# First full version of the fused graph-attention, residual and layer-norm kernel: hand-synchronised five-engine pipeline with split float32r matmuls

A Trainium2 kernel in raw Bass, reviewed for correctness before it was run.

## The reference

~~~python
import numpy as np
import jax
import jax.numpy as jnp
def _softmax(x, axis=-1):
    return jax.nn.softmax(x, axis=axis)
def _gelu(x):
    return jax.nn.gelu(x, approximate=True)
def _silu(x):
    return jax.nn.silu(x)
def _sigmoid(x):
    return jax.nn.sigmoid(x)
def _layernorm(x, axis=-1, eps=1e-05):
    m = jnp.mean(x, axis=axis, keepdims=True)
    v = jnp.var(x, axis=axis, keepdims=True)
    return (x - m) / jnp.sqrt(v + eps)
def _scatter_add(tgt, idx, src, axis=0):
    return tgt.at[idx].add(src)
def _segment_sum(src, seg, n):
    return jax.ops.segment_sum(src, seg, n)
kernel_name = 'mk_adj_resnorm_d1_adj_r2_2dc59d'
def setup_inputs(seed: int=0):
    np.random.seed(seed)
    _w = jnp.asarray
    def _rec_inputs():
        import jax
        import jax.numpy as jnp
        _gk = jax.random.key(seed)
        x = 0.0002141 + 1 * jax.random.normal(jax.random.fold_in(_gk, 1), (128, 64, 384), jnp.float32)
        _a = jax.random.bernoulli(jax.random.fold_in(_gk, 2), 0.125, (128, 64, 64))
        _a = jnp.logical_or(_a, jnp.eye(64, dtype=bool))
        adj = _a.astype(jnp.int32)
        return (x, adj)
    x, adj = _rec_inputs()
    def _L0_gnn_setup():
        import jax, jax.numpy as jnp
        import numpy as np
        B, S, HID, DEP, DS, NTYPES = (8, 128, 384, 64, 384, 45)
        NEG = -1000000000.0
        key = jax.random.key(seed)
        ks = jax.random.split(key, 10)
        sc = lambda fan_in: 1.0 / np.sqrt(fan_in)
        return {'h': jax.random.normal(ks[0], (B, S, HID), dtype=jnp.float32), 'dep_type_matrix': jax.random.randint(ks[1], (B, S, S), 0, NTYPES), 'dep_emb_table': jax.random.normal(ks[2], (NTYPES, DEP), dtype=jnp.float32), 'W1_w': jax.random.normal(ks[3], (HID + DEP, DS), dtype=jnp.float32) * sc(HID + DEP), 'W1_b': jnp.zeros((DS,), dtype=jnp.float32), 'W2_w': jax.random.normal(ks[4], (HID + DEP, DS), dtype=jnp.float32) * sc(HID + DEP), 'W2_b': jnp.zeros((DS,), dtype=jnp.float32), 'gcn_w': jax.random.normal(ks[5], (HID, HID), dtype=jnp.float32) * sc(HID), 'gcn_b': jnp.zeros((HID,), dtype=jnp.float32), 'Wo_w': jax.random.normal(ks[6], (DS, HID), dtype=jnp.float32) * sc(DS), 'Wo_b': jnp.zeros((HID,), dtype=jnp.float32)}
    _L0_gnn_all = _L0_gnn_setup()
    _L0_gnn_in = {k: v for k, v in _L0_gnn_all.items() if k in ('dep_emb_table', 'W1_w', 'W1_b', 'W2_w', 'W2_b', 'gcn_w', 'gcn_b', 'Wo_w', 'Wo_b')}
    del _L0_gnn_all
    return {'x': x, 'adj': adj, 'L0_gnn_dep_emb_table': _L0_gnn_in['dep_emb_table'], 'L0_gnn_W1_w': _L0_gnn_in['W1_w'], 'L0_gnn_W1_b': _L0_gnn_in['W1_b'], 'L0_gnn_W2_w': _L0_gnn_in['W2_w'], 'L0_gnn_W2_b': _L0_gnn_in['W2_b'], 'L0_gnn_gcn_w': _L0_gnn_in['gcn_w'], 'L0_gnn_gcn_b': _L0_gnn_in['gcn_b'], 'L0_gnn_Wo_w': _L0_gnn_in['Wo_w'], 'L0_gnn_Wo_b': _L0_gnn_in['Wo_b']}
def reference(x, adj, L0_gnn_dep_emb_table, L0_gnn_W1_w, L0_gnn_W1_b, L0_gnn_W2_w, L0_gnn_W2_b, L0_gnn_gcn_w, L0_gnn_gcn_b, L0_gnn_Wo_w, L0_gnn_Wo_b):
    import jax
    import jax.numpy as jnp
    def _L0_gnn_ref(h, dep_type_matrix, dep_emb_table, W1_w, W1_b, W2_w, W2_b, gcn_w, gcn_b, Wo_w, Wo_b):
        import jax, jax.numpy as jnp
        import numpy as np
        B, S, HID, DEP, DS, NTYPES = (8, 128, 384, 64, 384, 45)
        NEG = -1000000000.0
        adj = dep_type_matrix != 0
        dep_emb = dep_emb_table[dep_type_matrix]
        hi_t = jnp.einsum('bid,de->bie', h, W1_w[:HID])[:, :, None, :] + jnp.einsum('bijd,de->bije', dep_emb, W1_w[HID:]) + W1_b
        hj_t = jnp.einsum('bjd,de->bje', h, W2_w[:HID])[:, None, :, :] + jnp.einsum('bijd,de->bije', dep_emb, W2_w[HID:]) + W2_b
        relevance = jnp.sum(hi_t * hj_t, axis=-1)
        masked = jnp.where(adj, relevance, NEG)
        A = jax.nn.softmax(masked, axis=2)
        h_syn = h
        for _ in range(1):
            aggregated = jnp.einsum('bij,bjd->bid', A, h_syn)
            h_syn = jax.nn.relu(aggregated @ gcn_w + gcn_b)
        return h_syn @ Wo_w + Wo_b
    x = _layernorm(x + _L0_gnn_ref(x, adj, L0_gnn_dep_emb_table, L0_gnn_W1_w, L0_gnn_W1_b, L0_gnn_W2_w, L0_gnn_W2_b, L0_gnn_gcn_w, L0_gnn_gcn_b, L0_gnn_Wo_w, L0_gnn_Wo_b), axis=-1)
    return x
_drawn_inputs = setup_inputs
def setup_inputs(seed=0):
    import zlib
    import numpy as np
    out = dict(_drawn_inputs(seed))
    spreads = {'L0_gnn_W1_b': (0.0, 0.1),
     'L0_gnn_W2_b': (0.0, 0.1),
     'L0_gnn_gcn_b': (0.0, 0.1),
     'L0_gnn_Wo_b': (0.0, 0.1)}
    factors = {}
    for name, (base, spread) in spreads.items():
        noise = np.random.default_rng([zlib.crc32(name.encode()), seed]).standard_normal(out[name].shape)
        drawn = base * np.exp(spread * noise) if base else spread * noise
        out[name] = jnp.asarray(drawn.astype(out[name].dtype))
    for name, factor in factors.items():
        out[name] = (out[name] * factor).astype(out[name].dtype)
    return out
~~~

## The kernel

A first version; none has passed the check yet.

The kernel folds the two projections of the relevance score into one matrix M = W1·W2ᵀ plus bias columns, so that each step of 512 tokens needs only x·M, a product with xᵀ, and a masked softmax. Matmul operands are split into a float32r high part and a low part, and three products restore near-fp32 accuracy. Sixteen steps run as a software pipeline over five engines: scores for step s, graph convolution and output projection for step s-1, normalisation for step s-2. Manual semaphores share the eight PSUM banks among G, V, Y, S, the x transposes, O and the attention transposes.

~~~python
from contextlib import ExitStack
import concourse.bass as bass
from concourse import mybir
ALU = mybir.AluOpType
ACT = mybir.ActivationFunctionType
F32 = mybir.dt.float32
F32R = mybir.dt.float32r
I32 = mybir.dt.int32
AX_X = mybir.AxisListType.X
P = 128
NEG = -1000000000.0
EPS = 1e-05
def build(nc, x, adj, emb, W1, b1, W2, b2, gcn_w, gcn_b, Wo, bo, out):
    GRAPHS, NODES, HID = x.shape
    PAIRS = GRAPHS * NODES // P
    QN = 4
    STEPS = PAIRS // QN
    TOK = QN * P
    KC = HID // P
    DEP = emb.shape[1]
    YW = HID + 2
    x_t = x.rearrange("g n h -> (g n) h").rearrange("(t q p) h -> t p q h", q=QN, p=P)
    out_t = out.rearrange("g n h -> (g n) h").rearrange("(t q p) h -> t p q h", q=QN, p=P)
    adj_t = adj.rearrange("g i j -> (g i) j").rearrange("(t q p) j -> t p q j", q=QN, p=P)
    with ExitStack() as ctx:
        def sb(name, shape, dt=F32):
            return ctx.enter_context(nc.sbuf_tensor(name, shape, dt))
        def sem(name):
            return ctx.enter_context(nc.semaphore(name))
        x_in = [sb(f"x_in{b}", [P, QN, HID]) for b in range(2)]
        adj_in = [sb(f"adj_in{b}", [P, QN, NODES], I32) for b in range(2)]
        xb = [sb(f"xb{b}", [P, QN, HID]) for b in range(2)]
        keep = [sb(f"keep{b}", [P, QN, NODES]) for b in range(2)]
        fill = [sb(f"fill{b}", [P, QN, NODES]) for b in range(2)]
        xT_h, xT_l = (sb(n, [P, KC, TOK], F32R) for n in ("xT_h", "xT_l"))
        g_h, g_l = (sb(n, [P, KC, TOK], F32R) for n in ("g_h", "g_l"))
        y_h, y_l = (sb(n, [P, QN, YW], F32R) for n in ("y_h", "y_l"))
        aT_h, aT_l = (sb(n, [P, TOK], F32R) for n in ("aT_h", "aT_l"))
        h_h, h_l = (sb(n, [P, KC, TOK], F32R) for n in ("h_h", "h_l"))
        h = sb("h", [P, KC, TOK])
        row_d = sb("row_d", [P, QN])
        sc = sb("sc", [P, QN, NODES])
        ex = sb("ex", [P, QN, NODES])
        row_max = sb("row_max", [P, QN])
        row_sum = sb("row_sum", [P, QN])
        row_inv = sb("row_inv", [P, QN])
        att = sb("att", [P, TOK])
        res = sb("res", [P, QN, HID])
        total = sb("total", [P, QN])
        neg_mean = sb("neg_mean", [P, QN])
        squares = sb("squares", [P, QN])
        var = sb("var", [P, QN])
        rstd = sb("rstd", [P, QN])
        junk = sb("junk", [P, HID])
        out_sb = [sb(f"out_sb{b}", [P, QN, HID]) for b in range(2)]
        w1, w2, wg, wo = (sb(n, [P, KC, HID]) for n in ("w1", "w2", "wg", "wo"))
        w1d, w2d = (sb(n, [DEP, HID]) for n in ("w1d", "w2d"))
        w1T, w2T = (sb(n, [P, KC, HID]) for n in ("w1T", "w2T"))
        emb1 = sb("emb1", [DEP, 1])
        bias_rows = sb("bias_rows", [3 * KC, P])
        bias_cols = sb("bias_cols", [P, 3 * KC])
        b1c, b2c, gbc = (bias_cols[:, n * KC:(n + 1) * KC] for n in range(3))
        b1p, b2p, cc, wc = (sb(n, [P, KC]) for n in ("b1p", "b2p", "cc", "wc"))
        b1w = sb("b1w", [P, KC, P])
        beta = sb("beta", [P, 1])
        bo_b = sb("bo_b", [P, HID])
        m_h, m_l = (sb(n, [P, KC, HID], F32R) for n in ("m_h", "m_l"))
        wy_h, wy_l = (sb(n, [P, KC, YW], F32R) for n in ("wy_h", "wy_l"))
        wo_h, wo_l = (sb(n, [P, KC, HID], F32R) for n in ("wo_h", "wo_l"))
        ident = sb("ident", [P, P])
        half = sb("half", [P, QN])
        bank = [ctx.enter_context(nc.psum_tensor(f"bank{i}", [P, 512], F32)) for i in range(8)]
        G_BANK, V_BANK, Y_BANK, S_BANK, T_BANK, O_BANK, A_BANK = [0, 1, 2], [3, 4, 5], [6, 7, 0, 1], 2, [3, 4, 5], [0, 1, 6, 7], 2
        x_loaded = [sem(f"x_loaded{b}") for b in range(2)]
        adj_loaded = [sem(f"adj_loaded{b}") for b in range(2)]
        stored = [sem(f"stored{b}") for b in range(2)]
        w12_loaded, wg_loaded, wo_loaded, small_loaded, bo_loaded = (
            sem(n) for n in ("w12_loaded", "wg_loaded", "wo_loaded", "small_loaded", "bo_loaded"))
        ident_zero, ident_ready, half_ready, att_zero = (
            sem(n) for n in ("ident_zero", "ident_ready", "half_ready", "att_zero"))
        wT_ready, wT_copied, bp_ready, bp_added, b1w_ready = (
            sem(n) for n in ("wT_ready", "wT_copied", "bp_ready", "bp_added", "b1w_ready"))
        m_ready, m_rounded, cols_ready, cols_copied = (
            sem(n) for n in ("m_ready", "m_rounded", "cols_ready", "cols_copied"))
        w_rounded, w_split = (sem(n) for n in ("w_rounded", "w_split"))
        xT_ready, xT_rounded, xT_split = (sem(n) for n in ("xT_ready", "xT_rounded", "xT_split"))
        g_ready, g_rounded, g_split = (sem(n) for n in ("g_ready", "g_rounded", "g_split"))
        y_ready, y_rounded, y_split = (sem(n) for n in ("y_ready", "y_rounded", "y_split"))
        aT_ready, aT_rounded, aT_split = (sem(n) for n in ("aT_ready", "aT_rounded", "aT_split"))
        v_ready, h_stored, h_rounded, h_split = (sem(n) for n in ("v_ready", "h_stored", "h_rounded", "h_split"))
        s_ready, sc_chain, ex_ready, soft_chain, att_ready = (
            sem(n) for n in ("s_ready", "sc_chain", "ex_ready", "soft_chain", "att_ready"))
        o_ready, res_ready, mean_ready, squares_ready, var_ready, rstd_ready, out_ready = (
            sem(n) for n in ("o_ready", "res_ready", "mean_ready", "squares_ready", "var_ready", "rstd_ready", "out_ready"))
        mask_chain, mask_ready, xb_ready = (sem(n) for n in ("mask_chain", "mask_ready", "xb_ready"))
        def steps(eng, step):
            step(0, 0, 0)
            step(1, 0, 1)
            with eng.Fori(1, STEPS // 2 - 1) as i:
                step(2 * i, i, 2)
                step(2 * i + 1, i, 3)
            for s in range(STEPS - 2, STEPS + 2):
                step(s, s // 2, s)
        block = ctx.enter_context(nc.Block())
        @block.sync
        def _(sp):
            sp.dma_start(x_in[0][:], x_t[0]).then_inc(x_loaded[0], 16)
            for w, t in ((W1, w1), (W2, w2)):
                sp.dma_start(t[:], w[0:HID, :].rearrange("(c p) n -> p c n", p=P)).then_inc(w12_loaded, 16)
            sp.dma_start(adj_in[0][:], adj_t[0]).then_inc(adj_loaded[0], 16)
            sp.dma_start(wg[:], gcn_w.rearrange("(c p) n -> p c n", p=P)).then_inc(wg_loaded, 16)
            sp.dma_start(wo[:], Wo.rearrange("(c p) n -> p c n", p=P)).then_inc(wo_loaded, 16)
            sp.dma_start(x_in[1][:], x_t[1]).then_inc(x_loaded[1], 16)
            sp.dma_start(adj_in[1][:], adj_t[1]).then_inc(adj_loaded[1], 16)
            def step(s, k, r):
                b = r % 2
                if r + 2 < STEPS:
                    sp.wait_ge(xT_ready, KC * (s + 1))
                    sp.wait_ge(xb_ready, s + 1)
                    sp.dma_start(x_in[b][:], x_t[s + 2]).then_inc(x_loaded[b], 16)
                    sp.wait_ge(mask_ready, s + 1)
                    sp.dma_start(adj_in[b][:], adj_t[s + 2]).then_inc(adj_loaded[b], 16)
                if 2 <= r:
                    sp.wait_ge(out_ready, QN * (s - 1))
                    sp.dma_start(out_t[s - 2], out_sb[b][:]).then_inc(stored[b], 16)
            steps(sp, step)
            for b in range(2):
                sp.wait_ge(stored[b], 16 * (STEPS // 2))
        @block.gpsimd
        def _(pool):
            nc.gpsimd.memset(ident[:], 0.0).then_inc(ident_zero, 1)
            pool.wait_ge(ident_zero, 1)
            nc.gpsimd.affine_select(out=ident[:], in_=ident[:], compare_op=ALU.not_equal, fill=1.0, base=0,
                                    pattern=[[-1, P]], channel_multiplier=1).then_inc(ident_ready, 1)
            nc.gpsimd.memset(half[:], -0.5).then_inc(half_ready, 1)
            def mask(s, k, r):
                b = r % 2
                pool.wait_ge(adj_loaded[b], 16 * (k + 1))
                if r >= 2:
                    pool.wait_ge(sc_chain, 6 * (s - 1))
                nc.gpsimd.tensor_scalar(keep[b][:], adj_in[b][:], 1.0, None, ALU.min).then_inc(mask_chain, 1)
                pool.wait_ge(mask_chain, s + 1)
                nc.gpsimd.tensor_scalar(fill[b][:], keep[b][:], -1.0, -NEG, ALU.add, ALU.mult).then_inc(mask_ready, 1)
            mask(0, 0, 0)
            pool.wait_ge(bo_loaded, 16)
            def step(s, k, r):
                b = r % 2
                if 2 <= r:
                    if r == 2:
                        pool.wait_ge(half_ready, 1)
                    pool.wait_ge(var_ready, s - 1)
                    nc.gpsimd.tensor_tensor(rstd[:], var[:], half[:], ALU.pow).then_inc(rstd_ready, 1)
                if r + 1 < STEPS:
                    if b == 0:
                        mask(s + 1, k, r + 1)
                    else:
                        mask(s + 1, k + 1, r + 1)
                if r < STEPS:
                    pool.wait_ge(x_loaded[b], 16 * (k + 1))
                    if r >= 2:
                        pool.wait_ge(res_ready, QN * (s - 1))
                    nc.gpsimd.tensor_tensor(xb[b][:], x_in[b][:],
                                            bo_b[:].unsqueeze(1).broadcast_to([P, QN, HID]),
                                            ALU.add).then_inc(xb_ready, 1)
                if 1 <= r <= STEPS:
                    for m in range(KC):
                        pool.wait_ge(h_rounded, KC * (s - 1) + m + 1)
                        nc.gpsimd.tensor_tensor(h_l[:, m, :], h[:, m, :], h_h[:, m, :].bitcast(F32),
                                                ALU.subtract).then_inc(h_split, 1)
            steps(pool, step)
        @block.scalar
        def _(act):
            for n, v in enumerate((b1, b2, gcn_b)):
                act.dma_start(bias_rows[n * KC:(n + 1) * KC, :], v.rearrange("(c p) -> c p", p=P)).then_inc(small_loaded, 16)
            act.dma_start(w1d[:], W1[HID:HID + DEP, :]).then_inc(small_loaded, 16)
            act.dma_start(w2d[:], W2[HID:HID + DEP, :]).then_inc(small_loaded, 16)
            act.dma_start(emb1[:], emb[1:2, :].rearrange("a d -> d a")).then_inc(small_loaded, 16)
            act.dma_start(bo_b[:], bo.rearrange("(a d) -> a d", a=1).broadcast_to([P, HID])).then_inc(bo_loaded, 16)
            def round_xT(s):
                for c in range(KC):
                    act.wait_ge(xT_ready, KC * s + c + 1)
                    nc.scalar.activation(xT_h[:, c, :], bank[T_BANK[c]][:], ACT.Copy).then_inc(xT_rounded, 1)
            for e in range(KC):
                act.wait_ge(wT_ready, KC + e + 1)
                nc.scalar.activation(w2T[:, e, :], bank[3 + e][:, 0:HID], ACT.Copy).then_inc(wT_copied, 1)
            act.wait_ge(wg_loaded, 16)
            nc.scalar.activation(wy_h[:, :, 0:HID], wg[:], ACT.Copy).then_inc(w_rounded, 1)
            act.wait_ge(wo_loaded, 16)
            nc.scalar.activation(wo_h[:], wo[:], ACT.Copy).then_inc(w_rounded, 1)
            for c in range(KC):
                act.wait_ge(m_ready, c + 1)
                nc.scalar.activation(m_h[:, c, :], bank[c][:, 0:HID], ACT.Copy).then_inc(m_rounded, 1)
            act.wait_ge(cols_copied, 3)
            nc.scalar.activation(wy_h[:, :, HID], wc[:], ACT.Copy).then_inc(w_rounded, 1)
            nc.scalar.activation(wy_h[:, :, HID + 1], wc[:], ACT.Copy, scale=0.0).then_inc(w_rounded, 1)
            round_xT(0)
            def step(s, k, r):
                if 1 <= r <= STEPS:
                    act.wait_ge(aT_ready, s)
                    nc.scalar.activation(aT_h[:], bank[A_BANK][:], ACT.Copy).then_inc(aT_rounded, 1)
                if r < STEPS:
                    for m in range(KC):
                        act.wait_ge(g_ready, KC * s + m + 1)
                        nc.scalar.activation(g_h[:, m, :], bank[G_BANK[m]][:], ACT.Identity,
                                             bias=cc[:, m:m + 1]).then_inc(g_rounded, 1)
                if 1 <= r <= STEPS:
                    for m in range(KC):
                        act.wait_ge(v_ready, KC * (s - 1) + m + 1)
                        if r >= 2:
                            act.wait_ge(h_split, KC * (s - 2) + m + 1)
                        nc.scalar.activation(h[:, m, :], bank[V_BANK[m]][:], ACT.Relu,
                                             bias=gbc[:, m:m + 1]).then_inc(h_stored, 1)
                if r < STEPS:
                    for q in range(QN):
                        act.wait_ge(y_ready, QN * s + q + 1)
                        nc.scalar.activation(y_h[:, q, :], bank[Y_BANK[q]][:, 0:YW], ACT.Copy).then_inc(y_rounded, 1)
                if r + 1 < STEPS:
                    round_xT(s + 1)
                if r < STEPS:
                    act.wait_ge(sc_chain, 6 * (s + 1))
                    nc.scalar.activation(ex[:], sc[:], ACT.Exp).then_inc(ex_ready, 1)
                if 1 <= r <= STEPS:
                    for q in range(QN):
                        act.wait_ge(mean_ready, QN * (s - 1) + q + 1)
                        nc.scalar.activation(junk[:], res[:, q, :], ACT.Square, bias=neg_mean[:, q:q + 1],
                                             accum_out=squares[:, q:q + 1]).then_inc(squares_ready, 1)
            steps(act, step)
        @block.vector
        def _(dve):
            nc.vector.memset(att[:], 0.0).then_inc(att_zero, 1)
            def split_xT(s):
                for c in range(KC):
                    dve.wait_ge(xT_rounded, KC * s + c + 1)
                    nc.vector.tensor_tensor(xT_l[:, c, :], bank[T_BANK[c]][:], xT_h[:, c, :].bitcast(F32),
                                            ALU.subtract).then_inc(xT_split, 1)
            for e in range(KC):
                dve.wait_ge(wT_ready, e + 1)
                nc.vector.tensor_copy(w1T[:, e, :], bank[e][:, 0:HID]).then_inc(wT_copied, 1)
            dve.wait_ge(bp_ready, 2)
            nc.vector.tensor_copy(bias_cols[:], bank[7][:, 0:3 * KC]).then_inc(bp_added, 1)
            dve.wait_ge(bp_added, 1)
            nc.vector.tensor_tensor(b1p[:], bank[6][:, 0:KC], b1c, ALU.add).then_inc(bp_added, 1)
            nc.vector.tensor_tensor(b2p[:], bank[6][:, KC:2 * KC], b2c, ALU.add).then_inc(bp_added, 1)
            dve.wait_ge(bp_added, 3)
            nc.vector.tensor_copy(b1w[:], b1p[:].unsqueeze(2).broadcast_to([P, KC, P])).then_inc(b1w_ready, 1)
            dve.wait_ge(w_rounded, 1)
            nc.vector.tensor_tensor(wy_l[:, :, 0:HID], wg[:], wy_h[:, :, 0:HID].bitcast(F32),
                                    ALU.subtract).then_inc(w_split, 1)
            for c in range(KC):
                dve.wait_ge(m_rounded, c + 1)
                nc.vector.tensor_tensor(m_l[:, c, :], bank[c][:, 0:HID], m_h[:, c, :].bitcast(F32),
                                        ALU.subtract).then_inc(w_split, 1)
            dve.wait_ge(cols_ready, 1)
            nc.vector.tensor_copy(cc[:], bank[7][:, 0:KC]).then_inc(cols_copied, 1)
            nc.vector.tensor_copy(wc[:], bank[7][:, KC:2 * KC]).then_inc(cols_copied, 1)
            nc.vector.tensor_copy(beta[:], bank[7][:, 2 * KC:2 * KC + 1]).then_inc(cols_copied, 1)
            split_xT(0)
            dve.wait_ge(w_rounded, 4)
            nc.vector.tensor_tensor(wo_l[:], wo[:], wo_h[:].bitcast(F32), ALU.subtract).then_inc(w_split, 1)
            nc.vector.tensor_tensor(wy_l[:, :, HID], wc[:], wy_h[:, :, HID].bitcast(F32),
                                    ALU.subtract).then_inc(w_split, 1)
            nc.vector.tensor_copy(wy_l[:, :, HID + 1], wy_h[:, :, HID + 1].bitcast(F32)).then_inc(w_split, 1)
            def step(s, k, r):
                b = r % 2
                has_main, has_prev, has_norm = r < STEPS, 1 <= r <= STEPS, 2 <= r
                if has_prev:
                    dve.wait_ge(aT_rounded, s)
                    nc.vector.tensor_tensor(aT_l[:], bank[A_BANK][:], aT_h[:].bitcast(F32),
                                            ALU.subtract).then_inc(aT_split, 1)
                if has_norm:
                    dve.wait_ge(squares_ready, QN * (s - 1))
                    nc.vector.tensor_scalar(var[:], squares[:], 1.0 / HID, EPS, ALU.mult, ALU.add).then_inc(var_ready, 1)
                if has_main:
                    for m in range(KC):
                        dve.wait_ge(g_rounded, KC * s + m + 1)
                        nc.vector.scalar_tensor_tensor(out=g_l[:, m, :], in0=bank[G_BANK[m]][:], scalar=cc[:, m:m + 1],
                                                       in1=g_h[:, m, :].bitcast(F32), op0=ALU.add,
                                                       op1=ALU.subtract).then_inc(g_split, 1)
                if has_norm:
                    dve.wait_ge(rstd_ready, s - 1)
                    dve.wait_ge(stored[b], 16 * (k - 1))
                    for q in range(QN):
                        nc.vector.tensor_scalar(out_sb[b][:, q, :], res[:, q, :], neg_mean[:, q:q + 1],
                                                rstd[:, q:q + 1], ALU.add, ALU.mult).then_inc(out_ready, 1)
                if has_prev:
                    for m in range(KC):
                        dve.wait_ge(h_stored, KC * (s - 1) + m + 1)
                        nc.vector.tensor_copy(h_h[:, m, :], h[:, m, :]).then_inc(h_rounded, 1)
                if has_main:
                    for q in range(QN):
                        dve.wait_ge(y_rounded, QN * s + q + 1)
                        nc.vector.tensor_tensor(y_l[:, q, :], bank[Y_BANK[q]][:, 0:YW], y_h[:, q, :].bitcast(F32),
                                                ALU.subtract).then_inc(y_split, 1)
                    dve.wait_ge(y_split, QN * (s + 1))
                    nc.vector.scalar_tensor_tensor(out=row_d[:], in0=y_h[:, :, HID].bitcast(F32), scalar=beta[:, 0:1],
                                                   in1=y_l[:, :, HID].bitcast(F32), op0=ALU.add,
                                                   op1=ALU.add).then_inc(soft_chain, 1)
                    dve.wait_ge(soft_chain, 3 * s + 1)
                    dve.wait_ge(s_ready, s + 1)
                    blocks = bank[S_BANK][:].rearrange("p (q j) -> p q j", q=QN)
                    for g in range(2):
                        a = slice(g * NODES, (g + 1) * NODES)
                        nc.vector.tensor_tensor(sc[a, :, :], blocks[a, :, a],
                                                row_d[a, :].unsqueeze(2).broadcast_to([NODES, QN, NODES]),
                                                ALU.add).then_inc(sc_chain, 1)
                    dve.wait_ge(sc_chain, 6 * s + 2)
                    dve.wait_ge(mask_ready, s + 1)
                    nc.vector.tensor_tensor(sc[:], sc[:], keep[b][:], ALU.mult).then_inc(sc_chain, 1)
                    dve.wait_ge(sc_chain, 6 * s + 3)
                    nc.vector.tensor_tensor(sc[:], sc[:], fill[b][:], ALU.add).then_inc(sc_chain, 1)
                    dve.wait_ge(sc_chain, 6 * s + 4)
                    nc.vector.tensor_reduce(row_max[:], sc[:], AX_X, ALU.max).then_inc(sc_chain, 1)
                    dve.wait_ge(sc_chain, 6 * s + 5)
                    nc.vector.tensor_tensor(sc[:], sc[:], row_max[:].unsqueeze(2).broadcast_to([P, QN, NODES]),
                                            ALU.subtract).then_inc(sc_chain, 1)
                if r + 1 < STEPS:
                    split_xT(s + 1)
                def residual(q):
                    dve.wait_ge(o_ready, QN * (s - 1) + q + 1)
                    if q == 0:
                        dve.wait_ge(xb_ready, s)
                    nc.vector.tensor_tensor_reduce(out=res[:, q, :], in0=bank[O_BANK[q]][:, 0:HID],
                                                   in1=xb[1 - b][:, q, :], scale=1.0, scalar=0.0, op0=ALU.add,
                                                   op1=ALU.add, accum_out=total[:, q:q + 1]).then_inc(res_ready, 1)
                def mean(q):
                    dve.wait_ge(res_ready, QN * (s - 1) + q + 1)
                    nc.vector.tensor_scalar(neg_mean[:, q:q + 1], total[:, q:q + 1], -1.0 / HID, None,
                                            ALU.mult).then_inc(mean_ready, 1)
                if has_prev:
                    residual(0)
                    mean(0)
                if has_main:
                    dve.wait_ge(ex_ready, s + 1)
                    nc.vector.tensor_reduce(row_sum[:], ex[:], AX_X, ALU.add).then_inc(soft_chain, 1)
                    dve.wait_ge(soft_chain, 3 * s + 2)
                    nc.vector.reciprocal(row_inv[:], row_sum[:]).then_inc(soft_chain, 1)
                    dve.wait_ge(soft_chain, 3 * s + 3)
                    if r == 0:
                        dve.wait_ge(att_zero, 1)
                    att_b = att[:].rearrange("p (q j) -> p q j", q=QN)
                    for g in range(2):
                        a = slice(g * NODES, (g + 1) * NODES)
                        nc.vector.tensor_tensor(att_b[a, :, a], ex[a, :, :],
                                                row_inv[a, :].unsqueeze(2).broadcast_to([NODES, QN, NODES]),
                                                ALU.mult).then_inc(att_ready, 1)
                if has_prev:
                    for q in range(1, QN):
                        residual(q)
                        mean(q)
            steps(dve, step)
        @block.tensor
        def _(pe):
            def transpose_x(s, k, r):
                b = r % 2
                pe.wait_ge(x_loaded[b], 16 * (k + 1))
                for c in range(KC):
                    if r >= 2:
                        pe.wait_ge(h_stored, KC * (s - 2) + c + 1)
                    for q in range(QN):
                        last = nc.tensor.transpose(bank[T_BANK[c]][:, q * P:(q + 1) * P],
                                                   x_in[b][:, q, c * P:(c + 1) * P], ident[:])
                    last.then_inc(xT_ready, 1)
            def product(out_ap, terms):
                n = 3 * len(terms)
                i = 0
                for (l_h, l_l), (r_h, r_l) in terms:
                    for lt, rt in ((l_h, r_h), (l_h, r_l), (l_l, r_h)):
                        last = nc.tensor.matmul(out_ap, lt, rt, start=(i == 0), stop=(i == n - 1))
                        i += 1
                return last
            pe.wait_ge(ident_ready, 1)
            pe.wait_ge(w12_loaded, 32)
            for n, w in enumerate((w1, w2)):
                for e in range(KC):
                    for c in range(KC):
                        last = nc.tensor.transpose(bank[3 * n + e][:, c * P:(c + 1) * P],
                                                   w[:, c, e * P:(e + 1) * P], ident[:])
                    last.then_inc(wT_ready, 1)
            pe.wait_ge(small_loaded, 16 * 6)
            for n, w in enumerate((w1d, w2d)):
                for e in range(KC):
                    last = nc.tensor.matmul(bank[6][:, n * KC + e:n * KC + e + 1], w[:, e * P:(e + 1) * P],
                                            emb1[:], start=True, stop=True)
            last.then_inc(bp_ready, 1)
            nc.tensor.transpose(bank[7][:, 0:3 * KC], bias_rows[:], ident[0:3 * KC, 0:3 * KC]).then_inc(bp_ready, 1)
            pe.wait_ge(wT_copied, 2 * KC)
            for c in range(KC):
                for e in range(KC):
                    last = nc.tensor.matmul(bank[c][:, 0:HID], w1T[:, e, c * P:(c + 1) * P], w2T[:, e, :],
                                            start=(e == 0), stop=(e == KC - 1))
                last.then_inc(m_ready, 1)
            pe.wait_ge(bp_added, 3)
            pe.wait_ge(b1w_ready, 1)
            for n, (w, v) in enumerate(((w2T, b1p), (w1T, b2p))):
                for c in range(KC):
                    for e in range(KC):
                        nc.tensor.matmul(bank[7][:, n * KC + c:n * KC + c + 1], w[:, e, c * P:(c + 1) * P],
                                         v[:, e:e + 1], start=(e == 0), stop=(e == KC - 1))
            for e in range(KC):
                last = nc.tensor.matmul(bank[7][:, 2 * KC:2 * KC + 1], b1w[:, e, :], b2p[:, e:e + 1],
                                        start=(e == 0), stop=(e == KC - 1))
            last.then_inc(cols_ready, 1)
            transpose_x(0, 0, 0)
            def step(s, k, r):
                b = r % 2
                has_main, has_prev = r < STEPS, 1 <= r <= STEPS
                if has_main:
                    pe.wait_ge(xT_split, KC * (s + 1))
                    if r == 0:
                        pe.wait_ge(w_split, 4)
                    for m in range(KC):
                        if r >= 2 and m < 2:
                            pe.wait_ge(res_ready, QN * (s - 2) + m + 1)
                        if r >= 1 and m == 2:
                            pe.wait_ge(aT_split, s)
                        ms = slice(m * P, (m + 1) * P)
                        product(bank[G_BANK[m]][:], [((m_h[:, c, ms], m_l[:, c, ms]), (xT_h[:, c, :], xT_l[:, c, :]))
                                                     for c in range(KC)]).then_inc(g_ready, 1)
                if has_prev:
                    pe.wait_ge(aT_split, s)
                    if r == 1:
                        pe.wait_ge(y_split, QN)
                    for m in range(KC):
                        ms = slice(m * P, (m + 1) * P)
                        for q in range(QN):
                            qs = slice(q * P, (q + 1) * P)
                            last = product(bank[V_BANK[m]][:, qs], [((y_h[:, q, ms], y_l[:, q, ms]),
                                                                     (aT_h[:, qs], aT_l[:, qs]))])
                        last.then_inc(v_ready, 1)
                if has_main:
                    if r == 0:
                        pe.wait_ge(w_split, 7)
                    for q in range(QN):
                        if q < 2:
                            if r >= 2:
                                pe.wait_ge(res_ready, QN * (s - 2) + q + 3)
                        else:
                            pe.wait_ge(g_split, KC * s + q - 1)
                        qs = slice(q * P, (q + 1) * P)
                        product(bank[Y_BANK[q]][:, 0:YW], [((xT_h[:, c, qs], xT_l[:, c, qs]), (wy_h[:, c, :], wy_l[:, c, :]))
                                                           for c in range(KC)]).then_inc(y_ready, 1)
                    pe.wait_ge(g_split, KC * (s + 1))
                    for q in range(QN):
                        qs = slice(q * P, (q + 1) * P)
                        last = product(bank[S_BANK][:, qs], [((g_h[:, c, qs], g_l[:, c, qs]), (xT_h[:, c, qs], xT_l[:, c, qs]))
                                                             for c in range(KC)])
                    last.then_inc(s_ready, 1)
                if r + 1 < STEPS:
                    transpose_x(s + 1, k + b, r + 1)
                if has_prev:
                    pe.wait_ge(h_split, KC * s)
                    for q in range(QN):
                        if has_main and q < 2:
                            pe.wait_ge(y_split, QN * s + q + 3)
                        if not has_main:
                            pe.wait_ge(res_ready, QN * (s - 2) + q + 1)
                        qs = slice(q * P, (q + 1) * P)
                        product(bank[O_BANK[q]][:, 0:HID], [((h_h[:, c, qs], h_l[:, c, qs]), (wo_h[:, c, :], wo_l[:, c, :]))
                                                            for c in range(KC)]).then_inc(o_ready, 1)
                if has_main:
                    pe.wait_ge(att_ready, 2 * (s + 1))
                    for q in range(QN):
                        qs = slice(q * P, (q + 1) * P)
                        last = nc.tensor.transpose(bank[A_BANK][:, qs], att[:, qs], ident[:])
                    last.then_inc(aT_ready, 1)
            steps(pe, step)
_INS = ['x', 'adj', 'L0_gnn_dep_emb_table', 'L0_gnn_W1_w', 'L0_gnn_W1_b', 'L0_gnn_W2_w', 'L0_gnn_W2_b',
        'L0_gnn_gcn_w', 'L0_gnn_gcn_b', 'L0_gnn_Wo_w', 'L0_gnn_Wo_b']
_OUTS = [((128, 64, 384), 'float32')]
def kernel(**inputs):
    import numpy as _np
    import concourse.bacc as _bacc
    from concourse import mybir as _mybir
    from concourse.bass_utils import run_bass_kernel_spmd as _run
    nc = _bacc.Bacc("TRN2", target_bir_lowering=False, num_devices=1)
    arrays, args = {}, []
    for name in _INS:
        a = _np.ascontiguousarray(inputs[name])
        arrays[f"in_{name}_dram"] = a
        args.append(nc.dram_tensor(f"in_{name}_dram", a.shape, _mybir.dt.from_np(a.dtype), kind="ExternalInput").ap())
    for i, (shape, dtype) in enumerate(_OUTS):
        dt = _mybir.dt.from_np(_np.dtype(dtype))
        args.append(nc.dram_tensor(f"out_{i}_dram", shape, dt, kind="ExternalOutput").ap())
    build(nc, *args)
    r = _run(nc, [arrays], core_ids=[0])
    got = tuple(r.results[0][f"out_{i}_dram"] for i in range(len(_OUTS)))
    return got[0]
~~~

## The check

The check is the build for the chip, then a run in the instruction-level simulator with its race detector on. The run must end, and the outputs must be finite and agree with the reference within bounds. The ways it can end:

A. it passes
B. a data race: two accesses to the same memory (SBUF, PSUM or DRAM) that nothing orders, a PSUM bank conflict among them
C. a semaphore race: a wait that different increments can meet, or an increment or clear that is not ordered with a wait and can change what the wait sees
D. deadlock or hang: instructions wait on each other for ever, whether the build finds the cycle, the simulator stops, or the run times out
E. NaN or inf turns up in an output or on the way
F. wrong values: finite, but they differ from the reference by more than the check allows
G. a read of memory that was never written or still holds another tile's data, or an access out of bounds
H. the build refuses the kernel: no space, an operand or instruction that the hardware rules do not allow, or a check of the builder such as low-precision accumulation
I. the chip stops the program with an error

## The review, before the run

**Trip structure.** `eng.Fori(1, STEPS // 2 - 1)` gives i = 1..6, so steps 2..13. Steps 0, 1 and 14..17 are unrolled. Loads stop at x(15), and stores run at steps 2..17, eight per parity, which matches `16 * (STEPS // 2)`.

**PSUM banks.** The Trainium skill's PSUM page makes any two engines on one bank and quadrant a collision, reads included. Each bank was therefore followed through a step.
- Banks 0 and 1: G(s) waits `res_ready, QN * (s - 2) + m + 1`, the residual of O q=0,1 from step s-1. Y q=2,3 waits `g_split, KC * s + q - 1`. O q=0,1 waits `y_split, QN * s + q + 3`. At r=1, where G has no `res_ready` wait, PE has already waited `att_ready` 2, which follows all y splits.
- Bank 2: G m=2 waits `aT_split, s`. S waits `g_split, KC * (s + 1)`. The attention transpose waits `att_ready`, issued after S is read.
- Banks 3–5: `transpose_x` waits `h_stored` for the V chunk it overwrites. V(s) follows the `xT_split` wait at the top of the step.
- Banks 6 and 7: Y q=0,1 waits `res_ready … + q + 3`. O q=2,3 is covered by the `y_split` wait reaching QN·s+4.
- ScalarE rounds before VectorE splits each bank (`xT_rounded`, `g_rounded`, `y_rounded`, `aT_rounded`), so the two reads never overlap.
- Step 16 uses the `not has_main` wait on `res_ready`.

Accumulation groups within a bank are opened one after another, each complete before the next start flag. No partial sum loses its written bits.

**SBUF reuse.**
- `xT_h/l`, `g_h/l`, `y_h/l`, `aT_h/l` and `h_h/l` are rewritten only after a PE signal that follows their last matmul reader.
- `h` waits `h_split` from the previous step.
- `xb[b]` waits `res_ready, QN * (s - 1)`.
- `keep` and `fill` wait `sc_chain, 6 * (s - 1)`.
- `out_sb[b]` waits `stored[b], 16 * (k - 1)`: 0 at s=2, 112 at s=16, equal to the earlier stores.
- `x_in[b]` waits both of its readers.

**Same-engine dependencies.** The skill's VectorE page says program order does not protect a read after a write. `sc`, `row_max`, `row_sum`, `row_inv`, `total` and `y_l` all have waits. `wc`, `cc` and `beta` are covered through ScalarE's `cols_copied` wait and its later signals. `junk` is only overwritten in order by ScalarE.

**Counts.** `sc_chain` advances 6 per step and `soft_chain` 3. `w_split` reaches 4, then 7. `wT_copied` takes three increments from each of two engines and is awaited at the full 6. Shared DMA semaphores are awaited at their totals, 32 and 96.

**Deadlock.** In step order, DVE's `aT_l` needs PE's previous transpose. `g_l` needs G, which needs `xT_split`, earlier residuals and `aT_split`. O needs `y_split` and Pool's `h_split`. Pool's preceding mask and `xb` work needs only step s-1 results and loads. No cycle was found, and the prologue and drain also close.

**Mathematics.** M, `cc`, `wc` and `beta` match the expanded score for type 1, the only unmasked type. Masked entries become -1e9, and the diagonal keeps every row alive. `att` is zeroed off-block before the first transpose. Variance is population variance plus eps. Column HID+1 of both `wy` parts is written as zero.

**Space.** About 176 KB of SBUF per partition, all eight PSUM banks and 57 semaphores. Pool never touches PSUM, and no VectorE instruction has two PSUM inputs.

**Least trusted.** Builder acceptance: Pool's `ALU.pow` in `tensor_tensor`, Pool writing float32r `h_l`, `tensor_tensor_reduce`, and many register-valued waits inside `Fori`. Next is whether float32r writes round as the split assumes. If they do not, the low parts vanish and the scores, with a spread near 20, lose accuracy.

A 0.61, B 0.08, C 0.03, D 0.04, E 0.02, F 0.07, G 0.03, H 0.11, I 0.01

Forecast: A

## The result

The version failed with a data race.

~~~text
RaceCondition: Single-core race (core 0)
WRITE(junk) without proper synchronization with prior op WRITE(junk) which is Activation instruction #47, but this WRITE is only synchronized with Activation instructions through #46.
Prior Instruction I-383 : ACT Activation wait:S[mean_ready]>=1 out=[dt.float32@junk_set:[[384, 128], [1, 384]], dt.float32@squares_set:[[4, 128], [1, 1]]] in=[dt.float32@res_set:[[1536, 128], [1, 384]], dt.float32@neg_mean_set:[[4, 128], [1, 1]], 1, 0] func=ActivationFunctionType.Square  update:S[squares_ready]++1
Current Instruction I-385 : ACT Activation wait:S[mean_ready]>=2 out=[dt.float32@junk_set:[[384, 128], [1, 384]], dt.float32@squares_set+1:[[4, 128], [1, 1]]] in=[dt.float32@res_set+384:[[1536, 128], [1, 384]], dt.float32@neg_mean_set+1:[[4, 128], [1, 1]], 1, 0] func=ActivationFunctionType.Square  update:S[squares_ready]++1
~~~

## The repair

A later version passed the same check. Against the failing version:

~~~diff
--- before.py
+++ after.py
@@ -51,7 +51,7 @@
         squares = sb("squares", [P, QN])
         var = sb("var", [P, QN])
         rstd = sb("rstd", [P, QN])
-        junk = sb("junk", [P, HID])
+        junk = sb("junk", [P, 2, HID])
         out_sb = [sb(f"out_sb{b}", [P, QN, HID]) for b in range(2)]
         w1, w2, wg, wo = (sb(n, [P, KC, HID]) for n in ("w1", "w2", "wg", "wo"))
         w1d, w2d = (sb(n, [DEP, HID]) for n in ("w1d", "w2d"))
@@ -133,15 +133,6 @@
             nc.gpsimd.affine_select(out=ident[:], in_=ident[:], compare_op=ALU.not_equal, fill=1.0, base=0,
                                     pattern=[[-1, P]], channel_multiplier=1).then_inc(ident_ready, 1)
             nc.gpsimd.memset(half[:], -0.5).then_inc(half_ready, 1)
-            def mask(s, k, r):
-                b = r % 2
-                pool.wait_ge(adj_loaded[b], 16 * (k + 1))
-                if r >= 2:
-                    pool.wait_ge(sc_chain, 6 * (s - 1))
-                nc.gpsimd.tensor_scalar(keep[b][:], adj_in[b][:], 1.0, None, ALU.min).then_inc(mask_chain, 1)
-                pool.wait_ge(mask_chain, s + 1)
-                nc.gpsimd.tensor_scalar(fill[b][:], keep[b][:], -1.0, -NEG, ALU.add, ALU.mult).then_inc(mask_ready, 1)
-            mask(0, 0, 0)
             pool.wait_ge(bo_loaded, 16)
             def step(s, k, r):
                 b = r % 2
@@ -150,11 +141,6 @@
                         pool.wait_ge(half_ready, 1)
                     pool.wait_ge(var_ready, s - 1)
                     nc.gpsimd.tensor_tensor(rstd[:], var[:], half[:], ALU.pow).then_inc(rstd_ready, 1)
-                if r + 1 < STEPS:
-                    if b == 0:
-                        mask(s + 1, k, r + 1)
-                    else:
-                        mask(s + 1, k + 1, r + 1)
                 if r < STEPS:
                     pool.wait_ge(x_loaded[b], 16 * (k + 1))
                     if r >= 2:
@@ -222,7 +208,9 @@
                 if 1 <= r <= STEPS:
                     for q in range(QN):
                         act.wait_ge(mean_ready, QN * (s - 1) + q + 1)
-                        nc.scalar.activation(junk[:], res[:, q, :], ACT.Square, bias=neg_mean[:, q:q + 1],
+                        if r >= 2 or q >= 2:
+                            act.wait_ge(squares_ready, QN * (s - 1) + q - 1)
+                        nc.scalar.activation(junk[:, q % 2, :], res[:, q, :], ACT.Square, bias=neg_mean[:, q:q + 1],
                                              accum_out=squares[:, q:q + 1]).then_inc(squares_ready, 1)
             steps(act, step)
         @block.vector
@@ -233,6 +221,12 @@
                     dve.wait_ge(xT_rounded, KC * s + c + 1)
                     nc.vector.tensor_tensor(xT_l[:, c, :], bank[T_BANK[c]][:], xT_h[:, c, :].bitcast(F32),
                                             ALU.subtract).then_inc(xT_split, 1)
+            def mask(s, k, r):
+                b = r % 2
+                dve.wait_ge(adj_loaded[b], 16 * (k + 1))
+                nc.vector.tensor_scalar(keep[b][:], adj_in[b][:], 1.0, None, ALU.min).then_inc(mask_chain, 1)
+                dve.wait_ge(mask_chain, s + 1)
+                nc.vector.tensor_scalar(fill[b][:], keep[b][:], -1.0, -NEG, ALU.add, ALU.mult).then_inc(mask_ready, 1)
             for e in range(KC):
                 dve.wait_ge(wT_ready, e + 1)
                 nc.vector.tensor_copy(w1T[:, e, :], bank[e][:, 0:HID]).then_inc(wT_copied, 1)
@@ -276,6 +270,8 @@
                         nc.vector.scalar_tensor_tensor(out=g_l[:, m, :], in0=bank[G_BANK[m]][:], scalar=cc[:, m:m + 1],
                                                        in1=g_h[:, m, :].bitcast(F32), op0=ALU.add,
                                                        op1=ALU.subtract).then_inc(g_split, 1)
+                if has_main:
+                    mask(s, k, r)
                 if has_norm:
                     dve.wait_ge(rstd_ready, s - 1)
                     dve.wait_ge(stored[b], 16 * (k - 1))
@@ -319,9 +315,9 @@
                     dve.wait_ge(o_ready, QN * (s - 1) + q + 1)
                     if q == 0:
                         dve.wait_ge(xb_ready, s)
-                    nc.vector.tensor_tensor_reduce(out=res[:, q, :], in0=bank[O_BANK[q]][:, 0:HID],
-                                                   in1=xb[1 - b][:, q, :], scale=1.0, scalar=0.0, op0=ALU.add,
-                                                   op1=ALU.add, accum_out=total[:, q:q + 1]).then_inc(res_ready, 1)
+                    nc.vector.scalar_tensor_tensor(out=res[:, q, :], in0=bank[O_BANK[q]][:, 0:HID], scalar=1.0,
+                                                   in1=xb[1 - b][:, q, :], op0=ALU.mult, op1=ALU.add,
+                                                   accum_out=total[:, q:q + 1]).then_inc(res_ready, 1)
                 def mean(q):
                     dve.wait_ge(res_ready, QN * (s - 1) + q + 1)
                     nc.vector.tensor_scalar(neg_mean[:, q:q + 1], total[:, q:q + 1], -1.0 / HID, None,
~~~

## Which parts matter

Each of these was run through the same check:

- only the part of the repair at lines 54 to 54 (from `junk = sb("junk", [P, HID])`) of the failing version: was refused by the build ("AssertionError: activation free size mismatch: AP[0] has 768 elements per partition, AP[1] has 384 elements per partition /   line 171, in build: @block.scalar /   line 227, in _: steps(act, step)")
- only the part of the repair at lines 153 to 157 (from `if r + 1 < STEPS:`) of the failing version: deadlocked ("DeadlockException: Deadlock detected! / simulate(): machine quiescent with 30 timeline(s) still parked — deadlock: /   core 0 I-1603: parked on DeviceAcquire { device: Engine { engine: PE, component: WAIT_STAGE }, role: OTHER, parts: DeviceParts { mask: 65535, mode: 0 } }")
- only the part of the repair at lines 225 to 225 (from `nc.scalar.activation(junk[:], res[:, q, :], ACT.Square, bias=neg_mean[`) of the failing version: was refused by the build ("IndexError: too many indices for AP: access pattern is 2-dimensional, but 3 were indexed /   line 171, in build: @block.scalar /   line 229, in _: steps(act, step)")
- the repair without its part at lines 54 to 54 (from `junk = sb("junk", [P, HID])`) of the failing version: was refused by the build ("IndexError: too many indices for AP: access pattern is 2-dimensional, but 3 were indexed /   line 157, in build: @block.scalar /   line 215, in _: steps(act, step)")
- the repair without its part at lines 136 to 144 (from `def mask(s, k, r):`) of the failing version: failed with a data race ("RaceCondition: Single-core race (core 0) / READ(adj_in0) without proper synchronization with prior op WRITE(adj_in0) that updates adj_loaded0 to 32, but this READ only waited on adj_loaded0 >= 16. The prior op is SDMA packets on HWDGE queue of SP (qSPDynamicHW) engines 0,1,2,3,4,5,6,7,8,9,10,11,12,13,14,15 (#9 on engine 0). / Prior Instruction I-64 :  SP DMACopy wait:S[mask_ready]>=1 out=[dt.int32@adj_in0_set:[[256, 128], [64, 4], [1, 64]]] in=[dt.int32@in_adj_dram_set+65536:[[64, 128], [8192, 4], [1, 64]]] queue=qSPDynamicHW mode=Copy oob_is_err=True cc")
- the repair without its part at lines 225 to 225 (from `nc.scalar.activation(junk[:], res[:, q, :], ACT.Square, bias=neg_mean[`) of the failing version: was refused by the build ("AssertionError: activation free size mismatch: AP[0] has 768 elements per partition, AP[1] has 384 elements per partition /   line 157, in build: @block.scalar /   line 213, in _: steps(act, step)")

## Why

**The fault.** In `step` of the scalar block, four Square activations run per step, and all four write the same scratch tile:

`nc.scalar.activation(junk[:], res[:, q, :], ACT.Square, bias=neg_mean[:, q:q + 1], accum_out=squares[:, q:q + 1])`

The only wait in front of each is `act.wait_ge(mean_ready, QN * (s - 1) + q + 1)`. `mean_ready` is raised on VectorE by `mean(q)`, which waits for `res_ready`, itself raised by VectorE's `residual(q)`. Within a step, nothing in that chain depends on the previous Square having finished. Each Square raises `squares_ready`, but ScalarE never waits on it. VectorE does, only at the head of the next step, before `var`.

**The message.** At s = 1 the waits are 1, 2, 3, 4. I-383 waits `mean_ready` >= 1, so it is q = 0. I-385 waits >= 2, so it is q = 1. Their `squares` columns differ, while `junk` is the same [128, 384] region in both.

"Only synchronized … through #46" also fits. Between `mean(0)` and `mean(1)`, VectorE waits `ex_ready, s + 1`. `mean_ready` 2 therefore proves that the Exp just before the first Square has finished. By the code, 39 activations precede that Square. With the scalar block's seven DMA starts the count is 46, which makes the Square #47, if the tool counts DMA starts too.

The conflict lies within a step. Across steps, VectorE waits `squares_ready, QN * (s - 1)` before it can raise the next `mean_ready`.

**What removes it.** Two parts work together.
- `junk` becomes `[P, 2, HID]`, and Square q writes half `q % 2`.
- ScalarE waits `squares_ready, QN * (s - 1) + q - 1`. At s = 1, q = 2 waits for 1 and q = 3 for 2. At s = 2, q = 0 waits for 3, which is the previous step's q = 2, the last user of that half.

This orders the writes by completion, so it is a cure and not a silencing, and two Squares may still overlap. Each of the two parts was refused by the build when applied alone or left out alone, with an IndexError or a 768-against-384 size mismatch. The runs therefore show that the two need each other, not that the pair suffices.

**The rest of the repair.** Moving `mask` from Pool to VectorE, and replacing `tensor_tensor_reduce` by `scalar_tensor_tensor`, do not touch `junk`. The runs on the mask parts break the move in half.
- With only lines 153 to 157 removed, Pool still makes `mask(0, 0, 0)` and nothing later. `mask_ready` stops at 1. VectorE's step 1 waits for 2 before it reaches `residual(0)`, so the Squares never start. The printed line shows only a parked PE instruction.
- With lines 136 to 144 kept, Pool and VectorE both make mask 0. Pool's can bring `mask_ready` to 1, so SP may reload `adj_in0` while VectorE's mask read is unordered with it. The printed race on `adj_in0` says that.

**Not settled.** No run combines the `junk` parts with the old mask and the old residual. Whether either of those would have failed next is unknown. The smallest repair the evidence supports is the two `junk` parts together, not run. A single `junk` with `act.wait_ge(squares_ready, QN * (s - 1) + q)` should also order the writes, not run.

## On a chip

Probably only the checker objects. By the code nothing reads `junk`, so it does not matter which write lands last, and the `squares` columns that are used are distinct and awaited by VectorE through `squares_ready`. The Trainium skill's PSUM page also says that ScalarE's queue is strict FIFO; no chip run is shown.

## The review in hindsight

The review missed the fault, though it looked at the right tile. The step that went wrong is "`junk` is only overwritten in order by ScalarE." It treated program order on one engine as enough for two writes. Yet the same paragraph had just said that program order does not protect a read after a write on VectorE. Whether the check accepts a same-engine write after a write without a wait was not examined.

The code showed the gap. The only wait before each Square is on `mean_ready`. Tracing that through `mean` to `res_ready` and `residual`, and on to what those wait for, reaches PE, Pool and earlier ScalarE work such as the Exp, but within a step no path goes through the previous Square. A search for waits on `squares_ready` finds a single one, in VectorE's next step.

The other tiles rewritten by ScalarE (`xT_h`, `g_h`, `y_h`, `aT_h`, `h`, `ex`, `squares`) have consumers whose semaphores order the next write. `junk` has no reader and so gets no such ordering between the four writes of one step. The review placed its least trust in builder acceptance, and this version passed the build. B received 0.08.

## What to carry to other kernels

In hand-synchronised code, give every scratch output the same check as live data, including the unused full-size output of an instruction kept only for its accumulator. A tile that nothing reads has no consumer semaphore to order its next write, so, as this check showed for ScalarE, two writes to it from one engine can need a completion wait or separate buffers. For each rewrite, follow the wait back and ask whether it proves that the previous writer finished; a wait on another engine's unrelated progress does not. When a scratch tile is split into slots, change its shape, its index and its wait together.
